# A change to a kernel

A Trainium2 kernel in raw Bass for eight cores. Each change is traced through the code before it is run; then its result is given, and at the end why.

## The inputs

From the reference program:

~~~python
kernel_name = 'mk_seq_preln_d1_jaxref_1024_8365d5'
def setup_inputs(seed: int = 0):
    np.random.seed(seed)
    _w = jnp.asarray
    def _L0_attn_setup():
        import jax, jax.numpy as jnp
        import numpy as np
        HEADS = 16
        DIMS = [64, 64, 64, 64]
        EPS = 0.0001
        P_POW = 2
        def _cdist(Q, K):
            q2 = jnp.sum(Q * Q, axis=-1)
            k2 = jnp.sum(K * K, axis=-1)
            qk = jnp.einsum('hbtd,hbsd->hbts', Q, K)
            d2 = q2[..., :, None] + k2[..., None, :] - 2.0 * qk
            return jnp.sqrt(jnp.maximum(d2, 0.0))
        key = jax.random.key(seed)
        ks = jax.random.split(key, 4)
        b, t, d_in = (2, 2048, 1024)
        d_proj = HEADS * sum(DIMS)
        X = jax.random.normal(ks[0], (b, t, d_in), dtype=jnp.float32)
        W_in = jax.random.normal(ks[1], (d_in, d_proj), dtype=jnp.float32) * d_in ** (-0.5)
        b_in = jnp.zeros((d_proj,), dtype=jnp.float32)
        W_out = jax.random.normal(ks[2], (HEADS * DIMS[2], d_in), dtype=jnp.float32) * (HEADS * DIMS[2]) ** (-0.5)
        b_out = jnp.zeros((d_in,), dtype=jnp.float32)
        return {'X': X, 'W_in': W_in, 'b_in': b_in, 'W_out': W_out, 'b_out': b_out}
    _L0_attn_in = _L0_attn_setup()
    def _L0_ffn_setup():
        import jax, jax.numpy as jnp
        import numpy as np
        key = jax.random.key(seed)
        kx, kw = jax.random.split(key)
        x = jax.random.normal(kx, (32, 4096, 1024), dtype=jnp.float32)
        weight = jax.random.normal(kw, (1024, 1024), dtype=jnp.float32) * 0.01
        return {'x': x, 'weight': weight}
    _L0_ffn_in = _L0_ffn_setup()
    _d = {
        "L0_attn_X": _L0_attn_in["X"],
        "L0_attn_W_in": _L0_attn_in["W_in"],
        "L0_attn_b_in": _L0_attn_in["b_in"],
        "L0_attn_W_out": _L0_attn_in["W_out"],
        "L0_attn_b_out": _L0_attn_in["b_out"],
        "L0_ffn_weight": _L0_ffn_in["weight"],
    }
    _x0 = _d["L0_attn_X"]
    _d["L0_attn_X"] = jax.random.normal(jax.random.fold_in(jax.random.key(seed), 1), (4, 4096, 1024), dtype=_x0.dtype)
    del _x0
    return _d
~~~

## The kernel

This version passes the check below. Lines that stand in the diff are not repeated here, as marked.

~~~python
import contextlib
import numpy as np
import concourse.bass as bass
import concourse.mybir as mybir
from concourse.bass_utils import run_bass_kernel_spmd
from concourse.alu_op_type import AluOpType as ALU
AF = mybir.ActivationFunctionType
F32 = mybir.dt.float32
BF16 = mybir.dt.bfloat16
B, T, D = 4, 4096, 1024
HEADS = 16
TOWN = 2048
SLEN = 4096
NPAIR = HEADS // 2
NCH = D // 128
NT = SLEN // 128
NTO = TOWN // 128
EPS = 1e-4
LNEPS = 1e-5
NU = HEADS * 64
UPP = 128
NACC = HEADS * 4
GPP = 24
# ... lines 24 to 30 stand in the diff
    h = u // 64
    return h, (u // 16) % 4, u % 16
# ... lines 33 to 41 stand in the diff
    identb_h = nc.dram_tensor("identb", [128, 128], BF16, kind="ExternalInput").ap()
    cst_h = nc.dram_tensor("cst", [128, 4], F32, kind="ExternalInput").ap()
    esum_h = nc.dram_tensor("esum", [128, 36], F32, kind="ExternalInput").ap()
    y_h = nc.dram_tensor("y", [TOWN, D], F32, kind="ExternalOutput").ap()
    base = nc.sbuf_base
    top = [((base + 63) // 64) * 64]
    def at(name, shape, dtype, offset):
        return nc.alloc_sbuf_tensor_at(name, shape, dtype, offset=offset)
    def place(nbytes):
        o = top[0]
        top[0] += nbytes
        return o
    o_xnt = place(65536)
    o_st = place(12288)
    o_w = place(8192)
    o_v = [place(2 * VROW), place(2 * VROW)]
    o_k = [place(8192), place(8192)]
    o_q = [place(4096), place(4096)]
    o_h = place(28672)
# ... lines 61 to 74 stand in the diff
    Hp = [at(f"Hp{i}", [128, TOWN], BF16, o_h + 4096 * i) for i in range(NPAIR - 1)]
    Hp.append(at("Hp7", [128, TOWN], BF16, o_xnt + 61440))
    yr = at("yr", [128, YB * 2048], F32, o_yr)
    wr = [at(f"wr{i}", [128, 1024], BF16, o_yr + 4096 * i) for i in range(2 * YB)]
# ... lines 79 to 86 stand in the diff
    nc.const_aps.register(F32, LNEPS, cst[:, 1:2])
    nc.const_aps.register(F32, EPS * EPS, cst[:, 2:3])
    xst = [at(f"xst{i}", [128, D], F32, o_yr + 4096 * i) for i in range(4)]
    xn = [at(f"xn{i}", [128, D], BF16, o_yr + 16384 + 2048 * i) for i in range(2)]
# ... lines 91 to 103 stand in the diff
    es = contextlib.ExitStack()
    pS = [es.enter_context(nc.psum_tensor(f"pS{i}", [128, 1024], F32)) for i in range(2)]
    pA = [es.enter_context(nc.psum_tensor(f"pA{i}", [128, 512], F32)) for i in range(2)]
    pp = es.enter_context(nc.psum_tensor("pp", [128, 1024], F32))
    ppb = [pp[:, 0:512], pp[:, 512:1024]]
    pT0 = [pS[0][:, 0:512].bitcast(BF16), pS[0][:, 512:1024].bitcast(BF16)]
    pT1 = [pA[0][:].bitcast(BF16), pA[1][:].bitcast(BF16)]
    def sem(name):
        return es.enter_context(nc.semaphore(name))
    s_cst = sem("cst_loaded")
    s_xld = [sem(f"x_loaded{i}") for i in range(4)]
    s_ms = sem("ones_set")
    s_bn = sem("bn")
    s_rstd = sem("rstd")
# ... lines 118 to 127 stand in the diff
    s_kq = [sem("kq0"), sem("kq1")]
    s_S = sem("scores")
    s_p1 = sem("p1")
    s_p2 = sem("p2")
    s_p3 = sem("p3")
    s_sq = sem("squares")
    s_av = sem("av")
    s_se = sem("rowinv")
    s_n = sem("normalised")
    s_h = sem("h_done")
# ... lines 138 to 144 stand in the diff
    s_o = sem("outproj")
    s_x1 = sem("x1")
    s_bn2 = sem("bn2")
    s_rstd2 = sem("rstd2")
    s_xn2 = sem("xn2")
    s_pt2 = sem("pt2")
    s_x2t = sem("x2t")
    s_f = sem("ffn")
    s_y = sem("y_done")
# ... lines 154 to 169 stand in the diff
    def group_of(gi):
        if gi < 8:
            return "K", gi
        if gi < 12:
            return "Q", gi - 8
        if gi < 20:
            return "V", gi - 12
# ... lines 177 to 198 stand in the diff
                sync.wait_ge(s_hl, 2 * q + 2)
                for part in range(2):
                    c0 = part * 512
                    sync.dma_start(out=Kh[hp][64 + part:65 + part, :].rearrange("o (g n) -> o g n", n=512),
# ... lines 203 to 216 stand in the diff
            sync.dma_start(out=xt[t][:], in_=x_h[t * 128:(t + 1) * 128, :]).then_inc(s_xt[t], 16)
        sync.wait_ge(s_S, NU)
        sync.wait_ge(s_av, NU)
        sync.dma_start(out=boutb[:], in_=bout_h).then_inc(s_bo, 16)
        for t in range(7, NTO):
            sync.dma_start(out=xt[t][:], in_=x_h[t * 128:(t + 1) * 128, :]).then_inc(s_xt[t], 16)
        for t in range(NTO):
            sync.wait_ge(s_y, 2 * t + 2)
            sync.dma_start(out=y_h[t * 128:(t + 1) * 128, :], in_=xt[t][:]).then_inc(s_out, 16)
# ... lines 226 to 275 stand in the diff
            if u % 64 == 0:
                tensor.wait_ge(s_kq[hp], 96 * (h // 2 + 1))
            if u >= 2:
                tensor.wait_ge(s_p2, u - 1)
            else:
                tensor.wait_ge(s_xnt, NT)
            for k in range(2):
                s = 2 * g + k
                i = tensor.matmul(pS[u % 2][:, k * 512:(k + 1) * 512],
                                  Kh[hp][:, s * 128:(s + 1) * 128],
# ... lines 286 to 327 stand in the diff
                tensor.wait_ge(s_hl, 2)
                tensor.wait_ge(s_ms, 6)
            v = Vs[(h // 2) % 2]
            for k in range(2):
                s = 2 * g + k
                i = tensor.matmul(pA[n % 2][:], v[:, s * 192 + 64 * hp:s * 192 + 64 * hp + 128],
                                  wr[u % (2 * YB)][:, k * 512:(k + 1) * 512],
                                  start=(s == 0), stop=(s == NT - 1))
            i.then_inc(s_av, 1)
        for u in range(NU + LAG):
            if u < NU:
                scores(u)
                if u // UPP + 1 < NPAIR:
                    splice(u // UPP + 1, u % UPP - B0)
            if u >= LAG:
                weighted_v(u - LAG)
        def out_proj(t):
            if t == 0:
                tensor.wait_ge(s_wo, 16)
                tensor.wait_ge(s_h, NACC)
                tensor.wait_ge(s_p2, NU)
            if t >= 2:
                tensor.wait_ge(s_x1, t - 1)
            for half in range(2):
                for p in range(NPAIR):
                    i = tensor.matmul(pS[t % 2][:, half * 512:(half + 1) * 512],
                                      Hp[p][:, t * 128:(t + 1) * 128],
                                      woutb[:, p * D + half * 512:p * D + (half + 1) * 512],
                                      start=(p == 0), stop=(p == NPAIR - 1))
# ... lines 357 to 369 stand in the diff
            if t == 0:
                tensor.wait_ge(s_sg, NCH)
            for half in range(2):
                if t >= 1:
                    tensor.wait_ge(s_y, 2 * t - 1 + half)
                for c in range(NCH):
                    i = tensor.matmul(ppb[half], xn2T[t % 2][:, c * 128:(c + 1) * 128],
                                      sgn[:, c * D + half * 512:c * D + (half + 1) * 512],
                                      start=(c == 0), stop=(c == NCH - 1))
                i.then_inc(s_f, 1)
        out_proj(0)
        out_proj(1)
        for t in range(NTO):
            transpose_x(t)
            if t + 2 < NTO:
                out_proj(t + 2)
            ffn(t)
    def vector_prog(vector):
        def norm(t):
            vector.wait_ge(s_rstd, t + 1)
            vector.wait_ge(s_bn, 3 * t + 3)
            if t >= 2:
# ... lines 392 to 417 stand in the diff
                vector.wait_ge(s_kq[0], 96 * q)
                vector.wait_ge(s_kq[1], 96 * q)
            vector.tensor_scalar(out=hl[:, 0:512], in0=src[0:24, :], scalar1=cst[0:24, 3:4], scalar2=None,
                                 op0=ALU.mult).then_inc(s_hl, 1)
            vector.wait_ge(s_hl, 2 * q + 1)
            vector.scalar_tensor_tensor(out=hl[:, 512:1024], in0=src[0:24, :], scalar=cst[0:24, 3:4],
                                        in1=hl[:, 0:512], op0=ALU.mult, op1=ALU.subtract).then_inc(s_hl, 1)
        for i in range(2):
# ... lines 426 to 434 stand in the diff
                    vector.bn_stats(out=bns[t % 2][:, 6 * half:6 * half + 6],
                                    in_=xst[t % 4][:, 512 * half:512 * (half + 1)]).then_inc(s_bn, 1)
                vector.wait_ge(s_bn, 3 * t + 2)
# ... lines 438 to 447 stand in the diff
            o = (u % (2 * YB)) * 1024
            vector.scalar_tensor_tensor(out=yr[:, o:o + 1024], in0=yr[:, o:o + 1024], scalar=0.5 / EPS,
                                        in1=pS[u % 2][:], op0=ALU.add, op1=ALU.mult).then_inc(s_p2, 1)
# ... lines 451 to 470 stand in the diff
            acc = pA[n % 2][a0:a0 + 64, :]
            if step == 0:
                vector.wait_ge(s_se, n + 1)
                vector.tensor_tensor(out=acc, in0=acc, in1=sE[a0:a0 + 64, :], op=ALU.mult).then_inc(s_n, 1)
            elif step == 1:
                vector.wait_ge(s_n, 2 * n + 1)
                vector.tensor_tensor(out=acc, in0=acc, in1=sE[a0:a0 + 64, :], op=ALU.mult).then_inc(s_n, 1)
# ... lines 478 to 484 stand in the diff
                second(u)
            if u < NU - UPP:
                splice(u // UPP + 1, u % UPP - B0)
            k = u - 18 - LAG
            if k >= 0 and k % 16 < 3 and k // 16 < NACC:
                normalise(k // 16, k % 16)
        def stats(t):
            vector.wait_ge(s_o, t + 1)
            vector.wait_ge(s_xb, t + 1)
            vector.tensor_tensor(out=xt[t][:], in0=pS[t % 2][:], in1=xt[t][:], op=ALU.add).then_inc(s_x1, 1)
            vector.wait_ge(s_x1, t + 1)
            for half in range(2):
                vector.bn_stats(out=bns2[t % 2][:, 6 * half:6 * half + 6],
                                in_=xt[t][:, 512 * half:512 * (half + 1)]).then_inc(s_bn2, 1)
            vector.wait_ge(s_bn2, 3 * t + 2)
            vector.bn_aggr(out=mv[t % 2][:], in_=bns2[t % 2][:]).then_inc(s_bn2, 1)
            vector.wait_ge(s_bn2, 3 * t + 3)
            vector.wait_ge(s_rstd2, t + 1)
            if t >= 2:
                vector.wait_ge(s_pt2, t - 1)
            vector.tensor_scalar(out=xn2[t % 2][:], in0=xt[t][:], scalar1=mv[t % 2][:, 0:1],
                                 scalar2=rs[t % 2][:], op0=ALU.subtract, op1=ALU.mult).then_inc(s_xn2, 1)
        def finish_tile(t):
            for half in range(2):
                vector.wait_ge(s_f, 2 * t + half + 1)
                vector.tensor_tensor(out=xt[t][:, half * 512:(half + 1) * 512], in0=ppb[half],
                                     in1=xt[t][:, half * 512:(half + 1) * 512], op=ALU.add).then_inc(s_y, 1)
        stats(0)
        for t in range(1, NTO):
            stats(t)
            finish_tile(t - 1)
        finish_tile(NTO - 1)
# ... lines 517 to 535 stand in the diff
                scalar.wait_ge(s_av, u - 2 * YB + 1)
            else:
                scalar.wait_ge(s_xn, NT)
                scalar.wait_ge(s_pt, NT)
            o = (u % (2 * YB)) * 1024
            scalar.activation(out=yr[:, o:o + 1024], in_=pS[u % 2][:],
                              func=AF.Abs_reciprocal_sqrt).then_inc(s_p1, 1)
        def third(u):
            scalar.wait_ge(s_p2, u + 1)
            o = (u % (2 * YB)) * 1024
            scalar.activation(out=yr[:, o:o + 1024], in_=yr[:, o:o + 1024], func=AF.Abs_reciprocal_sqrt,
                              bias=EPS * EPS, scale=2.0 * EPS).then_inc(s_p3, 1)
        def row_inverse(n):
            hp = (n // 4) % 2
            a0, r0 = 64 * hp, 64 * (1 - hp)
            prev = n - 1 if n % 4 else n - 5
            scalar.wait_ge(s_av, 16 * n + 16)
            if prev >= 0:
                scalar.wait_ge(s_n, 2 * prev + 2)
            scalar.activation(out=sE[a0:a0 + 64, :], in_=pA[n % 2][r0:r0 + 64, :], func=AF.Abs_reciprocal_sqrt,
                              bias=EPS).then_inc(s_se, 1)
        for u in range(NU + DRAIN):
            if u < NU:
                first(u)
            if 1 <= u <= NU:
                third(u - 1)
            if u >= 16 + LAG and (u - 16 - LAG) % 16 == 0 and (u - 16 - LAG) // 16 < NACC:
                row_inverse((u - 16 - LAG) // 16)
        scalar.wait_ge(s_wf, 16)
        scalar.wait_ge(s_av, NU)
        for c in range(NCH):
            scalar.activation(out=sgn[:, c * D:(c + 1) * D], in_=wffn[:, c * D:(c + 1) * D],
                              func=AF.Sign).then_inc(s_sg, 1)
        for t in range(NTO):
            scalar.wait_ge(s_bn2, 3 * t + 3)
            if t >= 2:
                scalar.wait_ge(s_xn2, t - 1)
            scalar.activation(out=rs[t % 2][:], in_=mv[t % 2][:, 1:2], func=AF.Abs_reciprocal_sqrt,
                              bias=LNEPS).then_inc(s_rstd2, 1)
            scalar.wait_ge(s_pt2, t + 1)
            if t >= 2:
# ... lines 577 to 602 stand in the diff
            gpsimd.tensor_tensor(out=wr[u % (2 * YB)][:], in0=yr[:, o:o + 1024], in1=yr[:, o:o + 1024],
                                 op=ALU.mult).then_inc(s_sq, 1)
        for u in range(NU + DRAIN):
            if SQD <= u < NU + SQD:
# ... lines 607 to 620 stand in the diff
            gpsimd.tensor_tensor(out=xt[t][:], in0=xt[t][:], in1=boutb[:], op=ALU.add).then_inc(s_xb, 1)
    with es:
        with nc.Block() as block:
            block.sync(sync_prog)
            block.tensor(tensor_prog)
            block.vector(vector_prog)
            block.scalar(scalar_prog)
            block.gpsimd(gpsimd_prog)
    return nc
_NC_CACHE = None
def kernel(L0_attn_X, L0_attn_W_in, L0_attn_b_in, L0_attn_W_out, L0_attn_b_out, L0_ffn_weight):
    global _NC_CACHE
    X = np.asarray(L0_attn_X, dtype=np.float32)
    W_in = np.asarray(L0_attn_W_in, dtype=np.float32)
    b_in = np.asarray(L0_attn_b_in, dtype=np.float32)
    W_out = np.asarray(L0_attn_W_out, dtype=np.float32)
# ... lines 637 to 647 stand in the diff
    identb = np.eye(128, dtype=np.float32).astype(ml_dtypes.bfloat16)
    cstv = np.zeros((128, 4), dtype=np.float32)
    cstv[:, 0] = EPS
    cstv[:, 1] = LNEPS
    cstv[:, 2] = EPS * EPS
    guard = 1.0 + 2.0 ** -16
    for hp in range(2):
        cstv[12 * hp:12 * hp + 8, 3] = guard
        cstv[12 * hp + 8:12 * hp + 12, 3] = 0.25 * guard
    esum = np.zeros((128, 36), dtype=np.float32)
    esum[0:64, 11] = 1.0
    esum[64:128, 23] = 1.0
    if _NC_CACHE is None:
        _NC_CACHE = build_nc()
    nc = _NC_CACHE
    in_maps = []
    for c in range(8):
# ... lines 665 to 671 stand in the diff
    out = np.empty((B, T, D), dtype=np.float32)
    for c in range(8):
        b, half = c // 2, c % 2
        out[b, half * TOWN:(half + 1) * TOWN, :] = res.results[c]["y"]
    return out
~~~

## The check

Each version is built for the chip and then run in the instruction-level simulator with its race detector on. The run must end, and the outputs must be finite and agree with the reference within bounds. A version can fail by a data race, a semaphore race, a deadlock, NaN or inf, wrong values, a read of memory that it has not written, or a refusal by the build. The simulator fills memory that was never written with NaN and refuses most reads of bytes that still belong to an earlier tile.

## Change 1, to the kernel above

~~~diff
--- before.py
+++ after.py
@@ -24,7 +24,7 @@
 YB = 5
 LAG = 7
 SQD = 2
-B0 = 12
+B0 = 3
 DRAIN = 48
 VROW = NT * 192
 def unit(u):
@@ -33,9 +33,9 @@
 def build_nc():
     nc = bass.Bass("TRN2", target_bir_lowering=False)
     x_h = nc.dram_tensor("x", [SLEN, D], F32, kind="ExternalInput").ap()
-    win_h = nc.dram_tensor("w_in", [NPAIR, 128, NCH * 512], F32, kind="ExternalInput").ap()
-    bqkg_h = nc.dram_tensor("b_qkg", [128, 3 * NPAIR], F32, kind="ExternalInput").ap()
-    bv_h = nc.dram_tensor("b_v", [NPAIR, 128, 128], F32, kind="ExternalInput").ap()
+    wkq_h = nc.dram_tensor("w_kq", [NPAIR, 128, NCH * 256], F32, kind="ExternalInput").ap()
+    wvg_h = nc.dram_tensor("w_vg", [NPAIR, 128, NCH * 256], F32, kind="ExternalInput").ap()
+    bias_h = nc.dram_tensor("b_kqvg", [128, 4 * NPAIR], F32, kind="ExternalInput").ap()
     wout_h = nc.dram_tensor("w_out", [128, NCH * D], F32, kind="ExternalInput").ap()
     bout_h = nc.dram_tensor("b_out", [128, D], F32, kind="ExternalInput").ap()
     wffn_h = nc.dram_tensor("w_ffn", [128, NCH * D], F32, kind="ExternalInput").ap()
@@ -61,14 +61,17 @@
     o_yr = place(YB * 8192)
     o_sq = place(4096)
     o_se = place(2048)
-    o_bv = place(512)
-    o_bqkg = place(96)
+    o_vt = place(1024)
+    o_bias = place(128)
+    o_bq2 = place(32)
+    o_ident = place(256)
     o_cst = place(32)
     o_esum = place(160)
     o_lns = place(128)
     XnT = at("XnT", [128, NCH * SLEN], BF16, o_xnt)
     st = at("st", [128, SLEN + TOWN], BF16, o_st)
-    Wp = at("Wp", [128, NCH * 512], BF16, o_w)
+    Wkq = at("Wkq", [128, NCH * 256], BF16, o_w)
+    Wvg = at("Wvg", [128, NCH * 256], BF16, o_w + 4096)
     Vs = [at(f"Vs{i}", [128, VROW], BF16, o_v[i]) for i in range(2)]
     Kh = [at(f"Kh{i}", [68, SLEN], BF16, o_k[i]) for i in range(2)]
     Qh = [at(f"Qh{i}", [68, TOWN], BF16, o_q[i]) for i in range(2)]
@@ -79,8 +82,10 @@
     sq = at("sq", [128, 1024], F32, o_sq)
     hl = at("hl", [24, 1024], BF16, o_sq)
     sE = at("sE", [128, 512], F32, o_se)
-    bv = at("bv", [128, 128], F32, o_bv)
-    bqkg = at("bqkg", [128, 3 * NPAIR], F32, o_bqkg)
+    vt = at("vt", [128, 512], BF16, o_vt)
+    bias = at("bias", [128, 4 * NPAIR], F32, o_bias)
+    bq2 = at("bq2", [128, 1], F32, o_bq2)
+    ident = at("ident", [128, 128], BF16, o_ident)
     cst = at("cst", [128, 4], F32, o_cst)
     esum = at("esum", [128, 36], F32, o_esum)
     nc.const_aps.register(F32, EPS, cst[:, 0:1])
@@ -91,13 +96,11 @@
     bns = [at(f"bns{i}", [128, 12], F32, o_yr + 20480 + 64 * i) for i in range(2)]
     mv = [at(f"mv{i}", [128, 2], F32, o_lns + 32 * i) for i in range(2)]
     rs = [at(f"rs{i}", [128, 1], F32, o_lns + 64 + 32 * i) for i in range(2)]
-    ident0 = at("ident0", [128, 128], BF16, o_yr + 24576)
     woutb = at("woutb", [128, NCH * D], BF16, o_xnt)
     wffn = at("wffn", [128, NCH * D], F32, o_xnt + 16384)
     sgn = at("sgn", [128, NCH * D], BF16, o_yr + 16384)
     xt = [at(f"xt{i}", [128, D], F32, o_st + 4096 * i) for i in range(NTO)]
     boutb = at("boutb", [128, D], F32, o_yr + 12288)
-    ident1 = at("ident1", [128, 128], BF16, o_sq)
     xn2 = [at(f"xn2{i}", [128, D], BF16, o_yr + 2048 * i) for i in range(2)]
     xn2T = [at(f"xn2T{i}", [128, D], BF16, o_yr + 4096 + 2048 * i) for i in range(2)]
     bns2 = [at(f"bns2{i}", [128, 12], F32, o_yr + 8192 + 64 * i) for i in range(2)]
@@ -118,10 +121,16 @@
     s_xn = sem("xn")
     s_pt = sem("pt")
     s_xnt = sem("xnt")
-    s_w = sem("w_loaded")
-    s_bv = sem("bv_loaded")
+    s_wkq = sem("wkq_loaded")
+    s_wvg = sem("wvg_loaded")
     s_pp = sem("proj_done")
+    s_e0 = sem("first_pair_evac")
+    s_v0 = sem("first_pair_v")
     s_ppf = sem("proj_evac")
+    s_vt = sem("v_transposed")
+    s_v = sem("v_ready")
+    s_kc = sem("k_copied")
+    s_bq = sem("bq2")
     s_ksq = sem("k_squared")
     s_ksum = sem("k_summed")
     s_hl = sem("hl")
@@ -138,7 +147,6 @@
     s_wo = sem("wout_loaded")
     s_wf = sem("wffn_loaded")
     s_bo = sem("bout_loaded")
-    s_id = sem("ident_loaded")
     s_xt = [sem(f"xt_loaded{i}") for i in range(NTO)]
     s_xb = sem("xb")
     s_sg = sem("sgn")
@@ -154,16 +162,18 @@
     s_out = sem("stored")
     def pro_group(t):
         n, i = t // 4 - 1, t % 4
-        if n < 0:
+        if n < 0 or n > 7:
             return None
         if n < 4:
             return "KVQG"[i], n
         return ("KV"[i], n) if i < 2 else None
-    PRO = [pro_group(t) for t in range(NT + 2)]
+    PRO = [pro_group(t) for t in range(NT + 5)]
     PRO_IDX = {}
     for g in PRO:
         if g is not None:
             PRO_IDX[g] = len(PRO_IDX)
+    PRO_ORDER = [g for g in PRO if g is not None]
+    PRO_V = [g for g in PRO if g is not None and g[0] == "V"]
     PRO_SUMS = [g for g in PRO if g is not None and g[0] in "KQ"]
     def row_of(kind, n):
         return n if kind == "K" else 8 + n
@@ -177,22 +187,22 @@
         return "G", gi - 20
     def sync_prog(sync):
         sync.dma_start(out=cst[:], in_=cst_h).then_inc(s_cst, 16)
-        sync.dma_start(out=ident0[:], in_=identb_h).then_inc(s_cst, 16)
+        sync.dma_start(out=ident[:], in_=identb_h).then_inc(s_cst, 16)
         for t in range(NT):
             if t >= 4:
                 sync.wait_ge(s_xn, t - 3)
             sync.dma_start(out=xst[t % 4][:], in_=x_h[t * 128:(t + 1) * 128, :]).then_inc(s_xld[t % 4], 16)
             if t == 3:
-                sync.dma_start(out=bqkg[:], in_=bqkg_h).then_inc(s_cst, 16)
+                sync.dma_start(out=bias[:], in_=bias_h).then_inc(s_cst, 16)
                 sync.dma_start(out=esum[:], in_=esum_h).then_inc(s_cst, 16)
-                sync.dma_start(out=bv[:], in_=bv_h[0]).then_inc(s_bv, 16)
         for q in range(NPAIR):
             for hp in range(2):
                 a0 = 64 * hp
-                sync.wait_ge(s_ppf, GPP if q == 0 else GPP * q + 12)
                 if q >= 1:
+                    sync.wait_ge(s_ppf, GPP * (q - 1) + 12)
                     sync.wait_ge(s_S, UPP * (q - 1) + 64 * (hp + 1))
                 else:
+                    sync.wait_ge(s_e0, GPP)
                     sync.wait_ge(s_ms, 6)
                 sync.dma_start(out=Kh[hp][0:64, :], in_=st[a0:a0 + 64, 0:SLEN]).then_inc(s_kq[hp], 16)
                 sync.dma_start(out=Qh[hp][0:64, :], in_=st[a0:a0 + 64, SLEN:SLEN + TOWN]).then_inc(s_kq[hp], 16)
@@ -203,14 +213,10 @@
                                    in_=hl[12 * hp:12 * hp + 8, c0:c0 + 512]).then_inc(s_kq[hp], 16)
                     sync.dma_start(out=Qh[hp][66 + part:67 + part, :].rearrange("o (g n) -> o g n", n=512),
                                    in_=hl[12 * hp + 8:12 * hp + 12, c0:c0 + 512]).then_inc(s_kq[hp], 16)
-            if q + 1 < NPAIR:
-                sync.wait_ge(s_ppf, GPP * (q + 1))
-                sync.dma_start(out=bv[:], in_=bv_h[q + 1]).then_inc(s_bv, 16)
-        sync.wait_ge(s_ppf, GPP * NPAIR)
+        sync.wait_ge(s_ppf, GPP * (NPAIR - 1))
         sync.dma_start(out=wffn[:], in_=wffn_h).then_inc(s_wf, 16)
         sync.wait_ge(s_kq[0], 96 * NPAIR)
         sync.wait_ge(s_kq[1], 96 * NPAIR)
-        sync.dma_start(out=ident1[:], in_=identb_h).then_inc(s_id, 16)
         for t in range(7):
             if t == 5:
                 sync.wait_ge(s_av, UPP * (NPAIR - 1))
@@ -226,50 +232,51 @@
         sync.wait_ge(s_out, 16 * NTO)
     def tensor_prog(tensor):
         def project(kind, n, dst, c):
-            j0 = {"K": 0, "Q": 128, "G": 256}[kind]
-            return tensor.matmul(dst, Wp[:, c * 512 + j0:c * 512 + j0 + 128],
-                                 XnT[:, c * SLEN + n * 512:c * SLEN + (n + 1) * 512],
+            w = Wkq if kind in "KQ" else Wvg
+            j0 = c * 256 + (0 if kind in "KV" else 128)
+            return tensor.matmul(dst, w[:, j0:j0 + 128], XnT[:, c * SLEN + n * 512:c * SLEN + (n + 1) * 512],
                                  start=(c == 0), stop=(c == NCH - 1))
-        def project_v(t, dst):
-            k = t % 4
-            for c in range(NCH):
-                i = tensor.matmul(dst[:, k * 128:(k + 1) * 128],
-                                  XnT[:, c * SLEN + t * 128:c * SLEN + (t + 1) * 128],
-                                  Wp[:, c * 512 + 384:c * 512 + 512],
-                                  start=(c == 0), stop=(c == NCH - 1))
-            return i
-        def rowsum(dst, q, m, row):
-            tensor.wait_ge(s_ksq, m + 1 if q == 0 else 12 + 6 * (q - 1) + m // 2 + 1)
+        def turn_v(dst):
+            for k in range(4):
+                i = tensor.transpose(dst.bitcast(BF16)[:, k * 128:(k + 1) * 128],
+                                     vt[:, k * 128:(k + 1) * 128], ident[:])
+            i.then_inc(s_vt, 1)
+        def rowsum(dst, m, row):
             tensor.matmul(dst[0:24, :], esum[:, 11 - row:35 - row], sq[:, (m % 2) * 512:(m % 2) * 512 + 512],
                           start=(m == 0), stop=(m == 11)).then_inc(s_ksum, 1)
         tensor.wait_ge(s_cst, 64)
-        for t in range(NT + 2):
+        for t in range(NT + 3):
             if t < NT:
                 tensor.wait_ge(s_xn, t + 1)
                 if t >= 2:
                     tensor.wait_ge(s_xnt, t - 1)
                 for c in range(NCH):
                     i = tensor.transpose(pT0[t % 2][:, c * 128:(c + 1) * 128],
-                                         xn[t % 2][:, c * 128:(c + 1) * 128], ident0[:])
+                                         xn[t % 2][:, c * 128:(c + 1) * 128], ident[:])
                 i.then_inc(s_pt, 1)
             if PRO[t] is not None:
                 kind, n = PRO[t]
                 k = PRO_IDX[PRO[t]]
-                tensor.wait_ge(s_w, 16)
+                tensor.wait_ge(s_wkq, 16)
+                tensor.wait_ge(s_wvg, 16)
                 tensor.wait_ge(s_xnt, 4 * n + 4)
                 if k >= 2:
-                    tensor.wait_ge(s_ppf, k - 1)
-                if kind == "V":
-                    for tt in range(4 * n, 4 * n + 4):
-                        i = project_v(tt, ppb[k % 2])
-                else:
-                    for c in range(NCH):
-                        i = project(kind, n, ppb[k % 2], c)
+                    tensor.wait_ge(s_e0, k - 1)
+                if k >= 2 and PRO_ORDER[k - 2] in PRO_V:
+                    tensor.wait_ge(s_v0, PRO_V.index(PRO_ORDER[k - 2]) + 1)
+                for c in range(NCH):
+                    i = project(kind, n, ppb[k % 2], c)
                 i.then_inc(s_pp, 1)
+            if t >= 1 and PRO[t - 1] in PRO_V:
+                k = PRO_IDX[PRO[t - 1]]
+                tensor.wait_ge(s_e0, k + 1)
+                turn_v(ppb[k % 2])
             if t >= 4 and PRO[t - 4] in PRO_SUMS:
                 m = PRO_SUMS.index(PRO[t - 4])
-                rowsum(pA[0], 0, m, row_of(*PRO[t - 4]))
-        rowsum(pA[0], 0, 11, row_of(*PRO_SUMS[11]))
+                tensor.wait_ge(s_ksq, m + 1)
+                rowsum(pA[0], m, row_of(*PRO[t - 4]))
+        tensor.wait_ge(s_ksq, 12)
+        rowsum(pA[0], 11, row_of(*PRO_SUMS[11]))
         def scores(u):
             h, qc, g = unit(u)
             hp = h % 2
@@ -286,42 +293,64 @@
                                   Qh[hp][:, qc * 512:(qc + 1) * 512], start=True, stop=True)
             i.then_inc(s_S, 1)
         def splice(q, j):
+            g0 = GPP * (q - 1)
             if 0 <= j < 48:
                 gi, quarter = j // 4, j % 4
                 kind, n = group_of(gi)
                 if quarter == 0:
                     if gi == 0:
-                        tensor.wait_ge(s_w, 16 * (q + 1))
+                        tensor.wait_ge(s_wkq, 16 * (q + 1))
                         tensor.wait_ge(s_hl, 2 * q)
-                    tensor.wait_ge(s_ppf, GPP * q + max(0, gi - 1))
+                    if q >= 2 or gi >= 2:
+                        tensor.wait_ge(s_ppf, g0 + max(0, gi - 1))
+                    else:
+                        tensor.wait_ge(s_v0, 8)
                 for c in range(2 * quarter, 2 * quarter + 2):
                     i = project(kind, n, ppb[gi % 2], c)
                 if quarter == 3:
                     i.then_inc(s_pp, 1)
-            if 48 <= j < 84 and j % 6 < 2:
-                m = 2 * ((j - 48) // 6) + j % 6
+            if 49 <= j < 73 and j % 2 == 1:
+                m = (j - 49) // 2
                 if m == 0:
-                    tensor.wait_ge(s_ppf, GPP * q + 11)
-                rowsum(ppb[0], q, m, m)
-            if 49 <= j < 109:
-                gi, quarter = 12 + (j - 49) // 5, (j - 49) % 5
+                    tensor.wait_ge(s_ppf, g0 + 12)
+                else:
+                    tensor.wait_ge(s_ksq, 12 * q + m)
+                tensor.matmul(ppb[1], ident[:], st[:, m * 512:(m + 1) * 512],
+                              start=True, stop=True).then_inc(s_kc, 1)
+            if 52 <= j < 76 and j % 2 == 0:
+                m = (j - 52) // 2
+                tensor.wait_ge(s_ksq, 12 * q + m + 1)
+                rowsum(ppb[0], m, m)
+            if 76 <= j < 124:
+                gi, quarter = 12 + (j - 76) // 4, j % 4
                 kind, n = group_of(gi)
+                bank = ppb[(gi + 1) % 2]
                 if quarter == 0:
-                    tensor.wait_ge(s_ppf, GPP * q + gi)
-                if quarter < 4:
-                    if kind == "V":
-                        i = project_v(4 * n + quarter, ppb[1])
+                    if gi == 12:
+                        tensor.wait_ge(s_wvg, 16 * (q + 1))
+                        tensor.wait_ge(s_ksq, 12 * q + 12)
+                    elif gi == 13:
+                        tensor.wait_ge(s_hl, 2 * q + 2)
+                    elif gi < 22:
+                        tensor.wait_ge(s_v, 8 * (q - 1) + gi - 13)
                     else:
-                        for c in range(2 * quarter, 2 * quarter + 2):
-                            i = project(kind, n, ppb[1], c)
-                    if quarter == 3:
-                        i.then_inc(s_pp, 1)
+                        tensor.wait_ge(s_ppf, g0 + gi - 1)
+                for c in range(2 * quarter, 2 * quarter + 2):
+                    i = project(kind, n, bank, c)
+                if quarter == 3:
+                    i.then_inc(s_pp, 1)
+            if 81 <= j <= 109 and (j - 81) % 4 == 0:
+                n = (j - 81) // 4
+                tensor.wait_ge(s_ppf, g0 + 13 + n)
+                turn_v(ppb[(n + 1) % 2])
         def weighted_v(u):
             h, qc, g = unit(u)
             hp, n = h % 2, u // 16
             tensor.wait_ge(s_sq, u + 1)
-            if u % 128 == 0:
-                tensor.wait_ge(s_ppf, GPP * (h // 2 + 1))
+            if u == 0:
+                tensor.wait_ge(s_v0, 8)
+            elif u % UPP == 0:
+                tensor.wait_ge(s_v, 8 * (h // 2))
             if g == 0 and n >= 2:
                 tensor.wait_ge(s_h, n - 1)
             if u == 0:
@@ -357,13 +386,11 @@
             i.then_inc(s_o, 1)
         def transpose_x(t):
             tensor.wait_ge(s_xn2, t + 1)
-            if t == 0:
-                tensor.wait_ge(s_id, 16)
             if t >= 2:
                 tensor.wait_ge(s_x2t, t - 1)
             for c in range(NCH):
                 i = tensor.transpose(pT1[t % 2][:, c * 128:(c + 1) * 128],
-                                     xn2[t % 2][:, c * 128:(c + 1) * 128], ident1[:])
+                                     xn2[t % 2][:, c * 128:(c + 1) * 128], ident[:])
             i.then_inc(s_pt2, 1)
         def ffn(t):
             tensor.wait_ge(s_x2t, t + 1)
@@ -392,26 +419,32 @@
                 vector.wait_ge(s_pt, t - 1)
             vector.tensor_scalar(out=xn[t % 2][:], in0=xst[t % 4][:], scalar1=mv[t % 2][:, 0:1],
                                  scalar2=rs[t % 2][:], op0=ALU.subtract, op1=ALU.mult).then_inc(s_xn, 1)
-        def evac(q, k, kind, n, src):
-            vector.wait_ge(s_pp, k + 1)
-            if kind == "K":
-                vector.tensor_scalar(out=st[:, n * 512:(n + 1) * 512], in0=src,
-                                     scalar1=bqkg[:, 3 * q:3 * q + 1], scalar2=None,
+        def evac(q, gi, src):
+            kind, n = group_of(gi)
+            b0 = 4 * q + "KQVG".index(kind)
+            dst = {"K": st[:, n * 512:(n + 1) * 512], "Q": st[:, SLEN + (n % 4) * 512:SLEN + (n % 4 + 1) * 512],
+                   "V": vt[:], "G": Hp[q][:, (n % 4) * 512:(n % 4 + 1) * 512]}[kind]
+            vector.wait_ge(s_pp, GPP * q + gi + 1)
+            if kind == "Q":
+                vector.tensor_scalar(out=dst, in0=src, scalar1=bias[:, b0:b0 + 1], scalar2=-2.0,
+                                     op0=ALU.add, op1=ALU.mult).then_inc(s_ppf, 1)
+            else:
+                vector.tensor_scalar(out=dst, in0=src, scalar1=bias[:, b0:b0 + 1], scalar2=None,
                                      op0=ALU.add).then_inc(s_ppf, 1)
-            elif kind == "Q":
-                vector.tensor_scalar(out=st[:, SLEN + n * 512:SLEN + (n + 1) * 512], in0=src,
-                                     scalar1=bqkg[:, 3 * q + 1:3 * q + 2], scalar2=-2.0,
-                                     op0=ALU.add, op1=ALU.mult).then_inc(s_ppf, 1)
-            elif kind == "G":
-                vector.tensor_scalar(out=Hp[q][:, n * 512:(n + 1) * 512], in0=src,
-                                     scalar1=bqkg[:, 3 * q + 2:3 * q + 3], scalar2=None,
-                                     op0=ALU.add).then_inc(s_ppf, 1)
-            else:
-                vector.tensor_tensor(
-                    out=Vs[q % 2][:, n * 768:(n + 1) * 768].rearrange("p (t k e) -> p t k e", k=3, e=64)[:, :, 0:3:2, :],
-                    in0=src.rearrange("p (t k e) -> p t k e", k=2, e=64),
-                    in1=bv[:].rearrange("p (k e) -> p k e", k=2).unsqueeze(1).broadcast_to([128, 4, 2, 64]),
-                    op=ALU.add).then_inc(s_ppf, 1)
+        def place_v(q, n, src):
+            vector.wait_ge(s_vt, 8 * q + n + 1)
+            vector.tensor_copy(
+                out=Vs[q % 2][:, n * 768:(n + 1) * 768].rearrange("p (t k e) -> p t k e", k=3, e=64)[:, :, 0:3:2, :],
+                in_=src.bitcast(BF16)[:, 0:512].rearrange("p (t k e) -> p t k e", k=2, e=64)).then_inc(s_v, 1)
+        def k_square(q, m):
+            vector.wait_ge(s_kc, 12 * (q - 1) + m + 1)
+            if m == 0:
+                vector.wait_ge(s_kq[0], 96 * q)
+                vector.wait_ge(s_kq[1], 96 * q)
+            elif m >= 2:
+                vector.wait_ge(s_ksum, 12 * q + m - 1)
+            vector.tensor_tensor(out=sq[:, (m % 2) * 512:(m % 2) * 512 + 512], in0=ppb[1],
+                                 in1=st[:, m * 512:(m + 1) * 512], op=ALU.mult).then_inc(s_ksq, 1)
         def hi_lo(q, src):
             vector.wait_ge(s_ksum, 12 * (q + 1))
             if q >= 1:
@@ -426,9 +459,7 @@
             vector.memset(Vs[i][:].rearrange("p (t c) -> p t c", c=192)[:, :, 64:128], 1.0).then_inc(s_ms, 1)
             vector.memset(Kh[i][64:68, :], 1.0).then_inc(s_ms, 1)
             vector.memset(Qh[i][64:68, :], 1.0).then_inc(s_ms, 1)
-        vector.wait_ge(s_cst, 64)
-        vector.wait_ge(s_bv, 16)
-        for t in range(NT + 5):
+        for t in range(NT + 1):
             if t < NT:
                 vector.wait_ge(s_xld[t % 4], 16 * (t // 4 + 1))
                 for half in range(2):
@@ -438,10 +469,10 @@
                 vector.bn_aggr(out=mv[t % 2][:], in_=bns[t % 2][:]).then_inc(s_bn, 1)
             if 1 <= t <= NT:
                 norm(t - 1)
-            if 3 <= t and t - 3 < NT + 2 and PRO[t - 3] is not None:
-                kind, n = PRO[t - 3]
-                k = PRO_IDX[PRO[t - 3]]
-                evac(0, k, kind, n, ppb[k % 2])
+            if t == 3:
+                vector.wait_ge(s_cst, 64)
+                vector.tensor_scalar(out=bq2[:], in0=bias[:, 1:2], scalar1=-2.0, scalar2=None,
+                                     op0=ALU.mult).then_inc(s_bq, 1)
         hi_lo(0, pA[0])
         def second(u):
             vector.wait_ge(s_p1, u + 1)
@@ -451,20 +482,24 @@
         def splice(q, j):
             if 4 <= j <= 48 and j % 4 == 0:
                 gi = j // 4 - 1
-                kind, n = group_of(gi)
                 if gi == 0:
                     vector.wait_ge(s_kq[0], 96 * q)
                     vector.wait_ge(s_kq[1], 96 * q)
-                evac(q, GPP * q + gi, kind, n, ppb[gi % 2])
-            if 53 <= j <= 108 and (j - 53) % 5 == 0:
-                gi = 12 + (j - 53) // 5
-                kind, n = group_of(gi)
-                if gi == 12:
-                    vector.wait_ge(s_bv, 16 * (q + 1))
+                evac(q, gi, ppb[gi % 2])
+            if 50 <= j < 74 and j % 2 == 0:
+                k_square(q, (j - 50) // 2)
+            if j == 75:
+                hi_lo(q, ppb[0])
+            if 80 <= j <= 124 and j % 4 == 0:
+                gi = 12 + (j - 80) // 4
+                if 12 < gi < 20:
+                    vector.wait_ge(s_vt, 8 * q + gi - 12)
+                evac(q, gi, ppb[(gi + 1) % 2])
+            if 82 <= j <= 110 and (j - 82) % 4 == 0:
+                n = (j - 82) // 4
+                if n == 0:
                     vector.wait_ge(s_av, UPP * (q - 1))
-                evac(q, GPP * q + gi, kind, n, ppb[1])
-            if j == 85:
-                hi_lo(q, ppb[0])
+                place_v(q, n, ppb[(n + 1) % 2])
         def normalise(n, step):
             h, qc = n // 4, n % 4
             a0 = 64 * (h % 2)
@@ -478,7 +513,7 @@
             else:
                 gated = Hp[h // 2][a0:a0 + 64, qc * 512:(qc + 1) * 512]
                 vector.wait_ge(s_n, 2 * n + 2)
-                vector.wait_ge(s_ppf, GPP * (h // 2 + 1))
+                vector.wait_ge(s_e0, GPP) if h < 2 else vector.wait_ge(s_ppf, GPP * (h // 2))
                 vector.tensor_tensor(out=gated, in0=acc, in1=gated, op=ALU.mult).then_inc(s_h, 1)
         for u in range(NU + DRAIN):
             if u < NU:
@@ -517,19 +552,49 @@
     def scalar_prog(scalar):
         scalar.preload_act_table(AF.Abs_reciprocal_sqrt)
         scalar.wait_ge(s_cst, 64)
-        for t in range(NT + 2):
+        def evac(g):
+            kind, n = g
+            k = PRO_IDX[g]
+            src = ppb[k % 2]
+            scalar.wait_ge(s_pp, k + 1)
+            if kind == "K":
+                scalar.activation(out=st[:, n * 512:(n + 1) * 512], in_=src, func=AF.Identity,
+                                  bias=bias[:, 0:1]).then_inc(s_e0, 1)
+            elif kind == "Q":
+                scalar.wait_ge(s_bq, 1)
+                scalar.activation(out=st[:, SLEN + n * 512:SLEN + (n + 1) * 512], in_=src, func=AF.Identity,
+                                  bias=bq2[:], scale=-2.0).then_inc(s_e0, 1)
+            elif kind == "G":
+                scalar.activation(out=Hp[0][:, n * 512:(n + 1) * 512], in_=src, func=AF.Identity,
+                                  bias=bias[:, 3:4]).then_inc(s_e0, 1)
+            else:
+                if n >= 1:
+                    scalar.wait_ge(s_vt, n)
+                scalar.activation(out=vt[:], in_=src, func=AF.Identity, bias=bias[:, 2:3]).then_inc(s_e0, 1)
+        def place_v(g):
+            n = g[1]
+            scalar.wait_ge(s_vt, n + 1)
+            scalar.activation(
+                out=Vs[0][:, n * 768:(n + 1) * 768].rearrange("p (t k e) -> p t k e", k=3, e=64)[:, :, 0:3:2, :],
+                in_=ppb[PRO_IDX[g] % 2].bitcast(BF16)[:, 0:512].rearrange("p (t k e) -> p t k e", k=2, e=64),
+                func=AF.Copy).then_inc(s_v0, 1)
+        for t in range(NT + 5):
             if t < NT:
                 scalar.wait_ge(s_bn, 3 * t + 3)
                 if t >= 2:
                     scalar.wait_ge(s_xn, t - 1)
                 scalar.activation(out=rs[t % 2][:], in_=mv[t % 2][:, 1:2], func=AF.Abs_reciprocal_sqrt,
                                   bias=LNEPS).then_inc(s_rstd, 1)
-            if t >= 2:
+            if 2 <= t < NT + 2:
                 k = t - 2
                 scalar.wait_ge(s_pt, k + 1)
                 scalar.activation(out=XnT[:].rearrange("p (c s) -> p c s", s=SLEN)[:, :, k * 128:(k + 1) * 128],
                                   in_=pT0[k % 2].rearrange("p (c s) -> p c s", s=128),
                                   func=AF.Copy).then_inc(s_xnt, 1)
+            if 2 <= t < NT + 4 and PRO[t - 2] is not None:
+                evac(PRO[t - 2])
+            if t >= 3 and PRO[t - 3] in PRO_V:
+                place_v(PRO[t - 3])
         def first(u):
             scalar.wait_ge(s_S, u + 1)
             if u >= 2 * YB:
@@ -577,26 +642,18 @@
                 scalar.wait_ge(s_f, 2 * t - 2)
             scalar.activation(out=xn2T[t % 2][:], in_=pT1[t % 2], func=AF.Copy).then_inc(s_x2t, 1)
     def gpsimd_prog(gpsimd):
-        gpsimd.dma_start(out=Wp[:], in_=win_h[0]).then_inc(s_w, 16)
+        gpsimd.dma_start(out=Wkq[:], in_=wkq_h[0]).then_inc(s_wkq, 16)
+        gpsimd.dma_start(out=Wvg[:], in_=wvg_h[0]).then_inc(s_wvg, 16)
         for m, g in enumerate(PRO_SUMS):
             c0 = (0 if g[0] == "K" else SLEN) + g[1] * 512
-            gpsimd.wait_ge(s_ppf, PRO_IDX[g] + 1)
+            gpsimd.wait_ge(s_e0, PRO_IDX[g] + 1)
             if m >= 2:
                 gpsimd.wait_ge(s_ksum, m - 1)
             gpsimd.tensor_tensor(out=sq[:, (m % 2) * 512:(m % 2) * 512 + 512], in0=st[:, c0:c0 + 512],
                                  in1=st[:, c0:c0 + 512], op=ALU.mult).then_inc(s_ksq, 1)
-        gpsimd.wait_ge(s_ppf, GPP)
-        gpsimd.dma_start(out=Wp[:], in_=win_h[1]).then_inc(s_w, 16)
-        def k_square(q, i):
-            c0 = i * 1024
-            gpsimd.wait_ge(s_ppf, GPP * q + 2 * i + 2)
-            if i == 0:
-                gpsimd.wait_ge(s_kq[0], 96 * q)
-                gpsimd.wait_ge(s_kq[1], 96 * q)
-            else:
-                gpsimd.wait_ge(s_ksum, 12 * q + 2 * i)
-            gpsimd.tensor_tensor(out=sq[:], in0=st[:, c0:c0 + 1024], in1=st[:, c0:c0 + 1024],
-                                 op=ALU.mult).then_inc(s_ksq, 1)
+        gpsimd.wait_ge(s_e0, GPP)
+        gpsimd.dma_start(out=Wkq[:], in_=wkq_h[1]).then_inc(s_wkq, 16)
+        gpsimd.dma_start(out=Wvg[:], in_=wvg_h[1]).then_inc(s_wvg, 16)
         def square(u):
             gpsimd.wait_ge(s_p3, u + 1)
             o = (u % (2 * YB)) * 1024
@@ -607,14 +664,16 @@
                 square(u - SQD)
             if u < NU - UPP:
                 q, j = u // UPP + 1, u % UPP - B0
-                if 44 <= j < 80 and (j - 44) % 6 == 0:
-                    k_square(q, (j - 44) // 6)
-                if j == 112:
-                    gpsimd.wait_ge(s_ppf, GPP * (q + 1))
-                    if q + 1 < NPAIR:
-                        gpsimd.dma_start(out=Wp[:], in_=win_h[q + 1]).then_inc(s_w, 16)
-                    else:
-                        gpsimd.dma_start(out=woutb[:], in_=wout_h).then_inc(s_wo, 16)
+                if j == 52 and q + 1 < NPAIR:
+                    gpsimd.wait_ge(s_ppf, GPP * (q - 1) + 12)
+                    gpsimd.dma_start(out=Wkq[:], in_=wkq_h[q + 1]).then_inc(s_wkq, 16)
+            if UPP <= u < NU and u % UPP == 2:
+                q = u // UPP
+                gpsimd.wait_ge(s_ppf, GPP * q)
+                if q + 1 < NPAIR:
+                    gpsimd.dma_start(out=Wvg[:], in_=wvg_h[q + 1]).then_inc(s_wvg, 16)
+                else:
+                    gpsimd.dma_start(out=woutb[:], in_=wout_h).then_inc(s_wo, 16)
         gpsimd.wait_ge(s_bo, 16)
         for t in range(NTO):
             gpsimd.wait_ge(s_xt[t], 16)
@@ -637,11 +696,11 @@
     b_out = np.asarray(L0_attn_b_out, dtype=np.float32)
     W_ffn = np.asarray(L0_ffn_weight, dtype=np.float32)
     import ml_dtypes
-    win = W_in.reshape(NCH, 128, NPAIR, 2, 4, 64)[:, :, :, :, [1, 0, 3, 2], :]
-    win = np.ascontiguousarray(win.transpose(2, 1, 0, 4, 3, 5)).reshape(NPAIR, 128, NCH * 512)
+    wp = W_in.reshape(NCH, 128, NPAIR, 2, 4, 64).transpose(2, 1, 0, 4, 3, 5)
+    wkq = np.ascontiguousarray(wp[:, :, :, [1, 0]]).reshape(NPAIR, 128, NCH * 256)
+    wvg = np.ascontiguousarray(wp[:, :, :, [2, 3]]).reshape(NPAIR, 128, NCH * 256)
     bp = b_in.reshape(NPAIR, 2, 4, 64)
-    bqkg = np.ascontiguousarray(bp[:, :, [1, 0, 3], :].transpose(1, 3, 0, 2)).reshape(128, 3 * NPAIR)
-    bvb = np.ascontiguousarray(np.broadcast_to(bp[:, :, 2, :].reshape(NPAIR, 1, 128), (NPAIR, 128, 128)))
+    bkqvg = np.ascontiguousarray(bp[:, :, [1, 0, 2, 3], :].transpose(1, 3, 0, 2)).reshape(128, 4 * NPAIR)
     wout = np.ascontiguousarray(W_out.reshape(NCH, 128, D).transpose(1, 0, 2)).reshape(128, NCH * D)
     wffn = np.ascontiguousarray(W_ffn.T.reshape(NCH, 128, D).transpose(1, 0, 2)).reshape(128, NCH * D)
     boutb = np.ascontiguousarray(np.broadcast_to(b_out.reshape(1, D), (128, D)))
@@ -665,7 +724,7 @@
         b, half = c // 2, c % 2
         xb = X[b] if half == 0 else np.roll(X[b], -TOWN, axis=0)
         in_maps.append({
-            "x": np.ascontiguousarray(xb), "w_in": win, "b_qkg": bqkg, "b_v": bvb, "w_out": wout,
+            "x": np.ascontiguousarray(xb), "w_kq": wkq, "w_vg": wvg, "b_kqvg": bkqvg, "w_out": wout,
             "b_out": boutb, "w_ffn": wffn, "identb": identb, "cst": cstv, "esum": esum,
         })
     res = run_bass_kernel_spmd(nc, in_maps, core_ids=list(range(8)))
~~~

### Trace

1. Hunks in order.
- `B0` 12→3.
- DRAM inputs: `w_in` is split into `w_kq`/`w_vg`; the biases merge into `b_kqvg`.
- SBUF: `vt`, `bias`, `bq2`, `ident` are added; `bv`, `bqkg`, `ident0`, `ident1` go; `Wp` becomes `Wkq` and `Wvg`.
- Semaphores: `s_w`, `s_bv`, `s_id` go; `s_wkq`, `s_wvg`, `s_e0`, `s_v0`, `s_vt`, `s_v`, `s_kc`, `s_bq` come.
- `PRO` is longer.
- sync: new waits, bias loads removed.
- tensor: V is projected like K, then turned by `turn_v`; `splice` is rescheduled, with an identity copy of `st` into `ppb[1]`.
- vector: `evac`, `place_v`, `k_square`; prologue evacuation moves to scalar.
- gpsimd: two weight streams, squares only for the first pair.
- host: repacked weights and biases.

2. Host packing. The old order `[1, 0, 3, 2]` meant K, Q, G, V, so the raw order is Q, K, V, G. `wp` has axes pair, 128, chunk, kind, head, 64, and `wp[:, :, :, [1, 0]]` indexes the kind axis, giving K then Q. `[2, 3]` gives V then G. `project` uses offset 0 for K and V and 128 for Q and G, with stride 256: consistent. Bias columns run K, Q, V, G, matching `4 * q + "KQVG".index(kind)`.

3. Space. 65536+12288+8192+24576+16384+8192+28672+40960+4096+2048 = 210944. The small buffers 1024+128+32+256+32+160+128 add 1760, giving 212704 plus the aligned base. The Trainium skill gives about 208 KiB usable, 212992, which leaves 288 bytes for the base. The value of `nc.sbuf_base` is not printed. Growth is 832 bytes; this stays a residual risk.

4. Prologue schedule. `PRO` has K0 V0 Q0 G0 at t=4..7, and so on to G3 at 19, then K4 V4 at 20, 21, up to K7 V7 at 32, 33. Tensor runs t<35, so `turn_v` for V7 occurs at 34. Scalar evacuates `PRO[t-2]` up to t=35 and places V up to t=36. All 24 groups and 8 V blocks are covered. The sums K7 (t=32) would need t=36 and are done by the explicit `rowsum(pA[0], 11, ...)`.

5. Does the prologue deadlock? Tensor t=6 issues transposes, then Q0 waiting `s_e0`≥1 (scalar t=6, needing `s_pp`≥1 from tensor t=4). It then turns V0, waiting `s_e0`≥2 from scalar t=7. Scalar t=7 needs `s_bn` 24, `s_xn`≥6 and `s_pt`≥6, from tensor t=5: available. Tensor t=7 (G0, k=3) waits `s_v0`≥1 from scalar t=8, which needs `s_pt`≥7 and `s_vt`≥1, both from tensor t=6. At t=8, K1 needs `s_xnt`≥8, given by scalar t=9 before its evacuation. At the end, K7 needs `s_xnt`≥32 from scalar t=33, needing only tensor t=31. No cycle.

6. Prologue banks. V always has odd k, so `ppb[1]`. `turn_v` overwrites it after `s_e0`≥k+1, and the next odd group waits on `s_v0`. `vt` is rewritten by scalar only after `s_vt`≥n. The four bf16 transposes of `turn_v` write 512 bf16 columns, 1 KiB of one bank, in dense even runs, which the skill's PSUM page gives as landing at their own addresses.

7. New operands. Scalar waits `s_cst`≥64 before anything, which covers `bias`. `bq2` is written by vector at t=3 and guarded by `s_bq`; -2x + (-2b) equals the vector form. Sync issues those loads at t=3 without waiting on `s_xn`, so the early wait does not block. Identity and Copy are, per the skill's ScalarE page, filler functions in every table set.

8. Pair start in the loop, q=1. Tensor j=0 waits `s_wkq`≥32, `s_hl`≥2, `s_v0`≥8. Is `ppb[0]` free of K7's read? Tensor already waited `s_e0`≥24 in the last `turn_v`. For q=2, `s_ppf`≥24 is the full count of pair 1, because only vector increments `s_ppf` now, 24 per spliced pair. Sync's `24*(q-1)+12` and the final 168 agree.

9. Squares, j=49..74. Tensor copy m at j=49+2m waits `s_ppf` g0+12 or `s_ksq`≥12q+m, so `ppb[1]` was read. Vector `k_square` m at j=50+2m waits `s_kc` and `s_ksum`≥12q+m-1, which frees that `sq` half. Rowsum m at j=52+2m waits `s_ksq`≥12q+m+1. Middle trip m=5: copy at u=62, square at vector u=63, rowsum at tensor u=65; tensor scores(65) needs only second(63), so no cycle. `hl` shares the first half of `sq`; m=0 waits both `s_kq`≥96q, after the DMAs read it. One PSUM operand and one SBUF operand: legal on VectorE.

10. Two engines increment `s_ksq`: gpsimd twelve times, then vector. Could they mix? Vector's first increment follows `hi_lo(0)`, which needs `s_ksum`≥12, which needs `s_ksq`≥12. They cannot.

11. V and G, j=76..123. gi=12 uses `ppb[1]` after `s_ksq` 12q+12; gi=13 uses `ppb[0]` after `s_hl` 2q+2; gi=14 uses `ppb[1]` after place_v(0). `turn_v` n=0 at j=81 waits `s_ppf` g0+13 from vector j=80 and uses `ppb[1]`, the bank of gi=12. `place_v` n at vector j=82+4n precedes gi=14+n at tensor j=84+4n. gi=21 at j=112 waits 8(q-1)+8, place_v(7) at j=110. gi=22 and 23 wait `s_ppf` g0+21 and g0+22. The last evacuation at j=124 is u%128=127, so the pair fits.

12. `vt` in the loop: evac gi waits `s_vt`≥8q+gi-12, the previous turn. For gi=12 no such wait is added, but its `s_pp` increment comes from a matmul after the last turn, and the skill says matmuls complete in program order. Closed. `Vs[q % 2]` is rewritten after `s_av`≥128(q-1), the end of pair q-2; readers wait `s_v`≥8q.

13. Weights. `Wkq` for q+1 loads after `s_ppf` g0+12; `Wvg` at u%128=2 after all 24 of that pair. Counts give 16(q+1) at each use. `woutb` waits 168, after the last `XnT` read. `Hp[7]` overlays chunk 7, tokens 2048 on; G reads only tokens below 2048 and V precedes it. The `xt3` and `xt4` overlays on the weights follow 168 too.

14. `ident` stays resident, so dropping `s_id` leaves no unguarded read. `normalise` waits `s_e0` for the first pair and `s_ppf` 24·(h//2) afterwards, which covers the gate write.

15. No fault was found. The riskiest new access is `turn_v` reusing a bank and `vt`, closed by `tensor.wait_ge(s_ppf, g0 + 13 + n)` and the `s_vt`/`s_v` waits. The narrow SBUF margin is the main doubt. The forecast is a pass.

Verdict before the run: it passes the check (chance of passing: 84 in 100).

### Result

The version passed the check. It also gave the right result on a Trainium2 chip.

## Why change 1 passed

A near version deadlocked:

~~~text
DeadlockException: Deadlock detected!
simulate(): machine quiescent with 5 timeline(s) still parked — deadlock:
  Core 0: DVE waits for ACT, ACT waits for PE, PE waits for DVE.
  Core 0: DVE is stuck at I-10475 (EventSemaphore, just before kernel.py:480): p1 (Sem127) is 0 and must be >= 1. ACT I-14277 (Activation, kernel.py:606) would add 1, but comes 5 instructions after I-14272, where ACT is stuck; 1023 more instructions would add to it.
[cut]
~~~

From that version to this one:

~~~diff
--- before.py
+++ after.py
@@ -163,10 +163,10 @@
     def pro_group(t):
         n, i = t // 4 - 1, t % 4
-        if n < 0:
+        if n < 0 or n > 7:
             return None
         if n < 4:
             return "KVQG"[i], n
         return ("KV"[i], n) if i < 2 else None
-    PRO = [pro_group(t) for t in range(NT + 2)]
+    PRO = [pro_group(t) for t in range(NT + 5)]
     PRO_IDX = {}
     for g in PRO:
@@ -246,5 +246,5 @@
                           start=(m == 0), stop=(m == 11)).then_inc(s_ksum, 1)
         tensor.wait_ge(s_cst, 64)
-        for t in range(NT + 2):
+        for t in range(NT + 3):
             if t < NT:
                 tensor.wait_ge(s_xn, t + 1)
@@ -668,5 +668,5 @@
                     gpsimd.wait_ge(s_ppf, GPP * (q - 1) + 12)
                     gpsimd.dma_start(out=Wkq[:], in_=wkq_h[q + 1]).then_inc(s_wkq, 16)
-            if u >= UPP and u % UPP == 2:
+            if UPP <= u < NU and u % UPP == 2:
                 q = u // UPP
                 gpsimd.wait_ge(s_ppf, GPP * q)
~~~

The prologue is a hand-skewed pipeline, and the near version broke it at its last V block. `PRO` holds V7 at t=33. The tensor program turns it one trip later, through `if t >= 1 and PRO[t - 1] in PRO_V:`, so trip t=34 must exist. `for t in range(NT + 3):` supplies it. Trip 34 also reads `PRO[t]`, hence the longer `PRO` and its `n > 7` guard, which keeps index 36 from becoming a K group for a token block 8 that does not exist.

The near version ended the tensor loop at t=33. `s_vt` then stops at 7, while scalar's `place_v` for V7 at t=36 waits `scalar.wait_ge(s_vt, n + 1)`, that is 8. The message fits exactly. After that wait come one Copy activation, the waits on `s_S`, `s_xn` and `s_pt`, then the first `s_p1` activation: five instructions, as from I-14272 to I-14277. DVE waits for p1 in `second(0)`. PE is likely at `scores(2)`, waiting for `s_p2`.

The last hunk removes a second fault, which this run never reached. The gpsimd loop runs to `NU + DRAIN`, so with `u >= UPP` alone the trip u=1026 takes q=8 and waits for `s_ppf` at 192, while seven spliced pairs of 24 bring it only to 168. The bound `u < NU` drops that trip.

The deciding rule comes from the code: a wait needs an issued increment that reaches its count.

The trace in hindsight. The forecast was right. Step 4 decided it: "Tensor runs t<35, so `turn_v` for V7 occurs at 34", with scalar placing V up to t=36. That is exactly the trip the near version lacks. The trace did not check the gpsimd loop's drain trips past `NU`, where the bound `u < NU` is needed.

The buffer total of 212704 bytes and the 288-byte margin in step 3 recount correctly. That step rested on `nc.sbuf_base`, which is not printed; the passing build and the chip run settle that the layout fits. Step 5 checked the cycle mainly on early trips, so the ending depends on step 4's count.

To carry over. When a consumer stage moves one trip behind its producer in an unrolled multi-engine prologue, count each engine's last trip, and check that every semaphore's final total reaches the largest count waited for. Lengthen any schedule list the extra trips index, and guard its new entries.
